# A change to a kernel

A Trainium2 kernel in raw Bass. Each change is traced through the code before it is run; then its result is given, and at the end why.

## The inputs

From the reference program:

~~~python
kernel_name = 'mk_adj_resnorm_d2_adj_r2_90cfc2'
~~~

The reference program's inputs, by name, type and shape:

~~~text
x: float32 [4096, 128]
adj: float32 [4096, 4096]
L0_gnn_x2: float32 [4096, 128]
L0_gnn_eps1: float32 [1]
L0_gnn_eps2: float32 [1]
L0_gnn_W1: float32 [3, 128, 128]
L0_gnn_b1: float32 [3, 128]
L0_gnn_W2: float32 [3, 128, 128]
L0_gnn_b2: float32 [3, 128]
L0_gnn_Wm: float32 [128, 256]
L0_gnn_bm: float32 [128]
L1_gnn_gcn_w: float32 [128, 128]
L1_gnn_gcn_b: float32 [128]
L1_gnn_ln_g: float32 [128]
L1_gnn_ln_b: float32 [128]
L1_gnn_w_in: float32 [128, 512]
L1_gnn_conv_w: float32 [256, 4]
L1_gnn_conv_b: float32 [256]
L1_gnn_w_xp: float32 [256, 40]
L1_gnn_w_dt: float32 [8, 256]
L1_gnn_b_dt: float32 [256]
L1_gnn_A_log: float32 [256, 16]
L1_gnn_D_skip: float32 [256]
L1_gnn_w_out: float32 [256, 128]
~~~

## The kernel

This version passes the check below. Parts that the changes do not touch are left out, as marked.

~~~python
from contextlib import ExitStack
import concourse.bass as bass
from concourse import mybir
F32 = mybir.dt.float32
F32R = mybir.dt.float32r
ALU = mybir.AluOpType
ACT = mybir.ActivationFunctionType
P = 128
N = 4096
D = 128
TILE = 512
TILES = N // TILE
KB = N // P
CH = 4
CHUNKS = KB // CH
CHC = CH * TILE
Q = 4
GROUPS = TILE // 32
RG = TILE // P
LAYERS = 3
DI = 256
H = 2
S = 16
R = 8
TAPS = 4
EPS = 1e-5
def wait(eng, sem, value):
    if not isinstance(value, int) or value > 0:
        eng.wait_ge(sem, value)
AT = dict(pool_rs=5, pool_tail_rs=13, dve_dt=14, act_hn=5, act_hT=6, act_silu=11, act_bc=13,
# ... lines 31 to 33 left out
FILL = (1, 1, 6, 1, 0, 0, 0, 9, 8)
CONV = (0, 0, 0, 0, 0, 0, 0, 4, 4, 0, 0, 0, 0, 0, 0, 0)
PLAN = (2, 4, 1, 2, 3, 3, 3, 0, 0, 0, 0, 2, 3, 3, 3, 3)
AHEAD = sum(PLAN[AT['pe_gcn']:])
C_IN_O = (0, 2, 4, 6)
POOL = (1, 2, 3, 4, 5, 6, 7, 9, 11, 13, 15)
IN_BANK = (1, 2, 3, 4, 5, 6)
CARRIED = tuple(k for k in range(S) if k not in IN_BANK)
B_LOADS = ((1, 2), (3, 4), (5, 6), (7, 9), (11, 13), (15,))
B_LOAD_AT = {3: 2, 5: 3, 8: 4, 11: 5}
POOL_AFTER = {n: 2 if n <= 7 else 3 for n in POOL}
SUM_AFTER = 3
LATE = (S - 2, S - 1)
def gnn_mamba(nc, x, adj, x2, eps1, eps2, W1, b1, W2, b2, Wm, bm, gcn_w, gcn_b, ln_g, ln_b, w_in, conv_w,
              conv_b, w_xp, w_dt, b_dt, A_log, D_skip, w_out, out):
    POOL_B = POOL
    ctx = ExitStack()
    with ctx:
        def sem(name):
            return ctx.enter_context(nc.semaphore(name))
        def sb(name, shape, dt=F32, stack=ctx):
            return stack.enter_context(nc.sbuf_tensor(name, shape, dt))
        adjT = nc.dram_tensor("adjT", ((TILES - 1) * CHUNKS * P, CHC), F32, kind="Internal").ap()
        b_dram = nc.dram_tensor("b_dram", (2 * S, TILE), F32, kind="Internal").ap()
        mid = nc.dram_tensor("mid", (N, D), F32, kind="Internal").ap()
# ... lines 59 to 98 left out
        A = ExitStack()
# ... lines 100 to 103 left out
        NROWS = 4
# ... lines 105 to 115 left out
        B = ExitStack()
        NADJ = 4
# ... lines 118 to 132 left out
        NDA, NPR, NHS = 4, 4, 4
        LAG = 4
# ... lines 135 to 146 left out
        yT = ctx.enter_context(nc.psum_tensor("yT", [P, 2 * TILE], F32))
        turned0 = at + adjc + at
        bank = [yT[:, 0:TILE], yT[:, TILE:]]
        bank += [ctx.enter_context(nc.psum_tensor(f"bank{i}", [P, TILE], F32)) for i in range(2, 8)]
# ... lines 151 to 153 left out
        accB, M0, M1 = bank[7], bank[2], bank[3]
        O = bank[4][:, :].rearrange("p (g d) -> p g d", g=RG)
# ... lines 156 to 159 left out
        XP = 4
# ... lines 161 to 190 left out
        conv_summed, z_product = sem("conv_summed"), sem("z_product")
        u_ready, gate_ready = sem("u_ready"), sem("gate_ready")
        bcdt_product, bcdt_high, bcdt_low = sem("bcdt_product"), sem("bcdt_high"), sem("bcdt_low")
        dt_product = sem("dt_product")
        sp_abs_relu = sem("sp_abs_relu")
        sp_exp, sp_one_plus, sp_log = sem("sp_exp"), sem("sp_one_plus"), sem("sp_log")
        sp_error, sp_corrected, dt_ready = sem("sp_error"), sem("sp_corrected"), sem("dt_ready")
        dtu_ready = sem("dtu_ready")
        B_spread, C_spread = sem("B_spread"), sem("C_spread")
# ... lines 200 to 202 left out
        half_scanned = sem("half_scanned")
        dA_ready, start_set = sem("dA_ready"), sem("start_set")
        dBu_by_dve, dBu_by_pool = sem("dBu_by_dve"), sem("dBu_by_pool")
        scanned, state_kept = sem("scanned"), sem("state_kept")
        C_multiplied, summed = sem("C_multiplied"), sem("summed")
        skip_ready, y_turned, y_ready = sem("skip_ready"), sem("y_turned"), sem("y_ready")
        y_gated, projected = sem("y_gated"), sem("projected")
        last_summed = sem("last_summed")
        last_gated, last_projected = sem("last_gated"), sem("last_projected")
        o_mean, o_squares, o_var_eps, o_inv_dev = sem("o_mean"), sem("o_squares"), sem("o_var_eps"), sem("o_inv_dev")
        o_stats, o_mean_var = sem("o_stats"), sem("o_mean_var")
        o_mean_scaled, o_normed = sem("o_mean_scaled"), sem("o_normed")
        out_stored = sem("out_stored")
        last_stored = [sem(f"last_stored{k}") for k in range(2)]
        zeroed, selectors_ready, w_dt_parts = sem("zeroed"), sem("selectors_ready"), sem("w_dt_parts")
        WLOADS = 32
        XB = KB // XP
        def nB(n):
            return sum(1 for k in POOL_B if k < n)
        NPB = len(POOL_B)
        NVB = S - NPB
        turns = {5: [("B", 0), ("C", 1), ("C", 3), ("C", 5), ("C", 7), ("C", 8), ("B", 12), ("C", 11), ("C", 12), ("C", 14)],
                 6: [("B", 8), ("B", 10), ("C", 9), ("C", 10), ("B", 14), ("C", 13), ("C", 15)]}
        bank_of = {it: k for k in turns for it in turns[k]}
        dA_bank = {1: M1, 2: bank[6], 3: M1, 4: bank[6], 5: bank[6], 6: bank[6]}
        def spread_bank(kind, n):
            return bank[4] if kind == "C" and n in C_IN_O else bank[bank_of[kind, n]]
        def dve_slot(n, par):
            return (n - nB(n) + NVB * par) % 2
        def pool_slot(n, par):
            return (nB(n) + NPB * par) % 2
        def dBu(n, par):
            return dBuP[pool_slot(n, par)] if n in POOL_B else dBuV[dve_slot(n, par)]
        LAST = TILES - 1
        last_dA = ((M0, M1), (bank[7], bank[6]))
        in_bank5 = [k for k in range(S - 1) if k not in C_IN_O]
        def last_spread(n):
            return bank[4] if n in C_IN_O else M0 if n == S - 1 else bank[5]
        def last_B(n):
            i = n - 1 if n < 5 else n - 5
            return (b_sb[i // 2] if n < 5 else adjc[i // CH])[:, i % (2 if n < 5 else CH):i % (2 if n < 5 else CH) + 1, :]
        def last_dBu(n):
            return (dBuV[1], dBuP[1], dBuV[0], dBuP[0])[n % 4]
        def wait_low(eng, it, c):
            if c < 0:
                it, c = it - 1, c + CHUNKS
            if isinstance(it, int) and it <= 0:
                wait(eng, chunk_low, c + 1 if it == 0 else 0)
            elif c == 0:
                eng.wait_ge(low_by_pool, it)
            else:
                eng.wait_ge(chunk_low, (CHUNKS - 1) * it + c + 1)
        def stage_a_over(eng):
            eng.wait_ge(engines_through, 3)
            eng.wait_ge(ax1_summed, 1)
        block = ctx.enter_context(nc.Block())
        def load_rows(eng, quads, it, c):
            for q in quads:
                src = adj[bass.ds(it * TILE, TILE), TILE * c + P * q:TILE * c + P * q + P].rearrange("(g i) c -> i g c", g=GROUPS)
                eng.dma_start(rows[c % NROWS][32 * q:32 * q + 32, :, :], src).then_inc(rows_in[c % NROWS], 16)
        def load_x(eng, src, k, part):
            tiles = slice(XB // CH * part, XB // CH * (part + 1))
            eng.dma_start(xs[k][:, XB * part:XB * (part + 1), :].rearrange("p (t m) d -> p t (m d)", m=CH),
                          src.rearrange("(t p m) d -> p t (m d)", p=P, m=CH)[:, tiles]).then_inc(x_in[2 * part + k], 16)
        @block.sync
        def _(sp):
# ... lines 269 to 274 left out
            def stage_a(it, store):
                for c in range(CHUNKS):
                    sp.wait_ge(chunk_turned, CHUNKS * it + c + 1)
                    if store:
                        sp.dma_start(adjT[bass.ds(((it - 1) * CHUNKS + c) * P, P), :],
                                     at[c % 2][:, :, :].rearrange("p m t -> p (m t)")).then_inc(chunk_stored[c % 2], 16)
                    after = it + (c + NROWS) // CHUNKS
                    load_rows(sp, (0, 1), 0 if isinstance(after, int) and after == TILES else after, (c + NROWS) % CHUNKS)
                    if not store and c in (0, 2):
                        load_x(sp, x, 0, 2 + c // 2)
# ... lines 285 to 296 left out
            def load_adj(a, chunks):
                for c in chunks:
                    if isinstance(a, int) and a == 1 and c < NADJ:
                        sp.wait_ge(chunk_multiplied, CHUNKS * TILES + c + 3)
                    wait(sp, adjT_multiplied, CHUNKS * (a - 1) + c - NADJ + 1)
                    sp.dma_start(adjc[c % NADJ][:, :, :].rearrange("p m t -> p (m t)"),
                                 adjT[bass.ds(((a - 1) * CHUNKS + c) * P, P), :]).then_inc(adjT_in[c % NADJ], 16)
            def load_res(b, par):
                wait(sp, projected, b - 1)
                sp.dma_start(res[par][:, :, :], mid[bass.ds(b * TILE, TILE), :].rearrange("(g p) d -> p g d", g=RG))\
                    .then_inc(x1_tile_in[par], 16)
            def store(b):
                sp.wait_ge(o_normed, RG * (b + 1))
                sp.dma_start(out[bass.ds(b * TILE, TILE), :].rearrange("(g p) d -> p g d", g=RG), o_n[:, :, :])\
                    .then_inc(out_stored, 16)
            def window(b, par, tail, adj_):
                load_res(b, par)
                if adj_:
                    load_adj(b + 2, range(CHUNKS))
                if tail:
                    store(b - 1)
# ... lines 318 to 333 left out
        def _(pool):
# ... lines 335 to 338 left out
            def load(dst, src):
                loads.append(dst)
                pool.dma_start(dst, src).then_inc(weights_in, 16)
# ... lines 342 to 370 left out
            def x_lo(part):
                blocks = slice(XB * part, XB * (part + 1))
                for k in range(2):
                    pool.wait_ge(x_high, 2 * part + k + 1)
                    pool.wait_ge(chunk_low, 2 * part - 1 + k)
                    nc.gpsimd.tensor_tensor(xl[k][:, blocks, :], xs[k][:, blocks, :], xh[k][:, blocks, :], ALU.subtract)\
                        .then_inc(x_low_by_pool, 1)
# ... lines 378 to 393 left out
            def load_res(it, par):
                pool.dma_start(res[par][:, :, :], x[bass.ds(it * TILE, TILE), :].rearrange("(g p) d -> p g d", g=RG))\
                    .then_inc(x_tile_in, 16)
            def norm(it):
                pool.wait_ge(a_var_eps, it + 1)
                nc.gpsimd.tensor_tensor(rs[:, :], ve[:, :], neg_half[:, :], ALU.pow).then_inc(a_inv_dev, 1)
                pool.wait_ge(a_inv_dev, it + 1)
                nc.gpsimd.tensor_tensor(nb[:, :], mr[:, :], rs[:, :], ALU.mult).then_inc(a_mean_scaled, 1)
                pool.wait_ge(x1_normed, RG * (it + 1))
                pool.dma_start(mid[bass.ds(it * TILE, TILE), :].rearrange("(g p) d -> p g d", g=RG), xn[:, :, :])\
                    .then_inc(x1_stored, 16)
                pool.wait_ge(x1_stored, 16 * it + 16)
                pool.dma_start(xm[:, bass.ds(it * CH, CH), :].rearrange("p m d -> p (m d)"),
                               mid[bass.ds(it * TILE, TILE), :].rearrange("(p m) d -> p (m d)", m=CH)).then_inc(x1_in, 16)
            def low_first(it):
                n = CHUNKS * it
                pool.wait_ge(chunk_high, n + 1)
                pool.wait_ge(chunk_multiplied, n - 1)
                nc.gpsimd.tensor_tensor(al[0][:, :], at[0][:, :, :].rearrange("p m t -> p (m t)"), ah[0][:, :], ALU.subtract)\
                    .then_inc(low_by_pool, 1)
# ... lines 414 to 430 left out
            def front_rs(a):
                pool.wait_ge(f_var_eps, a + 1)
                nc.gpsimd.tensor_tensor(rs[:, :], ve[:, :], neg_half[:, :], ALU.pow).then_inc(f_inv_dev, 1)
                pool.wait_ge(f_inv_dev, a + 1)
                nc.gpsimd.tensor_tensor(nb[:, :], mr[:, :], rs[:, :], ALU.mult).then_inc(f_mean_scaled, 1)
            def tail_rs(b):
                pool.wait_ge(o_var_eps, b + 1)
                nc.gpsimd.tensor_tensor(rs2[:, :], ve2[:, :], neg_half[:, :], ALU.pow).then_inc(o_inv_dev, 1)
                pool.wait_ge(o_inv_dev, b + 1)
                nc.gpsimd.tensor_tensor(nb2[:, :], mr2[:, :], rs2[:, :], ALU.mult).then_inc(o_mean_scaled, 1)
            def window(b, par, tail, front):
                for n in range(S):
                    if n in POOL_B:
# ... lines 444 to 454 left out
            def window_last():
                for n in range(1, S):
                    if n < 5:
                        pool.wait_ge(b_in[(n - 1) // 2], 16 * (len(B_LOADS) // 2 * LAST + 1))
                    else:
                        pool.wait_ge(last_b_in[(n - 5) // CH], 16)
                    pool.wait_ge(dtu_ready, LAST + 1)
                    pool.wait_ge(scanned, S * LAST + n - 3)
                    nc.gpsimd.tensor_tensor(last_dBu(n)[:, :, 1:], dtu[1][:, :, :], last_B(n).to_broadcast([P, H, TILE]),
                                            ALU.mult).then_inc(dBu_by_pool, 1)
                    if n == AT['pool_tail_rs']:
                        tail_rs(LAST - 1)
# ... lines 467 to 479 left out
        def _(act):
# ... lines 481 to 484 left out
            def x_hi(part):
                blocks = slice(XB * part, XB * (part + 1))
                for k in range(2):
                    act.wait_ge(x_in[2 * part + k], 16)
                    nc.scalar.activation(xh[k][:, blocks, :], xs[k][:, blocks, :], ACT.Copy).then_inc(x_high, 1)
            def hi(it, c):
                n = CHUNKS * it + c
                act.wait_ge(chunk_turned, n + 1)
                wait(act, chunk_multiplied, n - 1)
                nc.scalar.activation(ah[c % 2][:, :], at[c % 2][:, :, :].rearrange("p m t -> p (m t)"), ACT.Copy)\
                    .then_inc(chunk_high, 1)
            def first(it):
                for k in range(2):
                    act.wait_ge(ax_summed[k], it + 1)
                    nc.scalar.activation(hid[k][0][:, :], acc[k][:, :], ACT.Identity, scale=eps_sb[:, k:k + 1])\
                        .then_inc(layer_in[k], 1)
            def layer(it, l):
                for k in range(2):
                    act.wait_ge(layer_product, 2 * (LAYERS * it + l) + k + 1)
                    nc.scalar.activation(hid[k][l + 1][:, :], lay[k][:, :], ACT.Relu, bias=bias_sb[:, k, l:l + 1])\
                        .then_inc(layer_out, 1)
            def norm_apply(it):
                act.wait_ge(a_mean_scaled, it + 1)
                wait(act, x1_stored, 16 * it)
                for q in range(RG):
                    nc.scalar.activation(xn[:, q, :], ysum[:, q, :], ACT.Identity, bias=nb[:, q:q + 1], scale=rs[:, q:q + 1])\
                        .then_inc(x1_normed, 1)
# ... lines 512 to 561 left out
            def front_ax(a):
                act.wait_ge(ax1_summed, a + 1)
                wait(act, gcn_product, a)
                nc.scalar.activation(axT[:, :], accB[:, :], ACT.Copy).then_inc(ax1_ready, 1)
            def front_relu(a):
                act.wait_ge(gcn_product, a + 1)
                nc.scalar.activation(gT[:, :], M0[:, :], ACT.Relu, bias=gcn_b_sb[:, :]).then_inc(gcn_relu, 1)
            def front_stats(a):
                act.wait_ge(g_turned, a + 1)
# ... lines 571 to 581 left out
            def front_hn(a):
                act.wait_ge(f_mean_scaled, a + 1)
                wait(act, h_turned, a)
                for q in range(RG):
                    nc.scalar.activation(hn[:, q, :], M0g[:, q, :], ACT.Identity, bias=nb[:, q:q + 1],
                                         scale=rs[:, q:q + 1]).then_inc(f_normed, 1)
            def front_hT(a):
                act.wait_ge(h_turned, a + 1)
                wait(act, z_product, H * a)
                nc.scalar.activation(hT[:, 0:TAPS - 1], hT[:, TILE:TILE + TAPS - 1], ACT.Copy).then_inc(history_kept, 1)
                act.wait_ge(history_kept, a + 1)
                nc.scalar.activation(hT[:, TAPS - 1:], M1[:, :], ACT.Identity, bias=ln_b_sb[:, :], scale=ln_g_sb[:, :])\
                    .then_inc(h_ready, 1)
            def front_silu(a, par):
                front_u(a, par)
                front_gate(a, par)
            def front_u(a, par):
                wait(act, y_gated, a - 1)
                for h, m in enumerate((M0, M1)):
                    act.wait_ge(conv_summed, H * a + h + 1)
                    nc.scalar.activation(u[par][:, h, :], m[:, :], ACT.Silu, bias=conv_b_sb[:, h:h + 1]).then_inc(u_ready, 1)
            def front_gate(a, par):
                for h, m in enumerate((M0, M1)):
                    act.wait_ge(z_product, H * a + h + 1)
                    nc.scalar.activation(sz[par][:, 2 * h:2 * h + 2, :].rearrange("p q d -> p (q d)"), m[:, :], ACT.Silu)\
                        .then_inc(gate_ready, 1)
                act.preload_act_table_set("natural_log_exp_and_others")
            def front_bc(a, par, m=M0):
                act.wait_ge(bcdt_product, a + 1)
                wait(act, C_spread, S * (a - 1))
                nc.scalar.activation(bc[par][:, :], m[:, :], ACT.Copy).then_inc(bcdt_high, 1)
                nc.scalar.activation(b_rows[:, :], m[0:S, :], ACT.Copy).then_inc(b_rows_ready, 1)
                act.wait_ge(b_rows_ready, a + 1)
                act.dma_start(b_dram[S * par:S * par + S, :], b_rows[:, :]).then_inc(b_stored, 16)
            def front_sp(a, par, step, ms=(M1, M0)):
                if step == 0:
                    act.wait_ge(dt_product, H * (a + 1))
                    wait(act, dt_ready, a)
                    for h, m in enumerate(ms):
                        nc.scalar.activation(sp_a[:, h, :], m[:, :], ACT.Abs, bias=b_dt_sb[:, h:h + 1]).then_inc(sp_abs_relu, 1)
                        nc.scalar.activation(sp_r[:, h, :], m[:, :], ACT.Relu, bias=b_dt_sb[:, h:h + 1]).then_inc(sp_abs_relu, 1)
                else:
                    act.wait_ge(sp_abs_relu, 4 * a + 4)
                    nc.scalar.activation(sp_a[:, :, :], sp_a[:, :, :], ACT.Exp, scale=-1.0).then_inc(sp_exp, 1)
                    act.wait_ge(sp_exp, a + 1)
# ... lines 627 to 629 left out
            def skip_term(b, par):
                wait(act, summed, S * (b - 1) + 1)
                for h in range(H):
                    nc.scalar.activation(skip[:, h, :], u[par][:, h, :], ACT.Copy, scale=D_sb[:, h:h + 1])\
                        .then_inc(skip_ready, 1)
            def tail_copy(b):
                for h in range(H):
                    act.wait_ge(y_turned, H * b + h + 1)
                    if h == 0:
                        wait(act, projected, b)
                    nc.scalar.activation(y[:, h, :], bank[h], ACT.Copy).then_inc(y_ready, 1)
            def load_B(b, par, load):
                if load == 0:
                    act.wait_ge(b_stored, 16 * (b + 1))
                wait(act, dBu_by_pool, NPB * b + (2 * load - 2 if load > 1 else load - 1))
                states = B_LOADS[load]
                k = states[0]
                rows_ = b_dram[S * par:S * par + S, :]
                if states[-1] - k == 2:
                    rows_ = rows_.rearrange("(k two) t -> two k t", two=2)[1][k // 2:k // 2 + 2, :]
                else:
                    rows_ = rows_[k:k + len(states), :]
                act.dma_start(b_sb[load % 2][:, 0:len(states), :], rows_.partition_broadcast(P)).then_inc(b_in[load % 2], 16)
            def load_B_rest():
                act.wait_ge(adjT_multiplied, CHUNKS * LAST)
                for j in range(3):
                    many = min(CH, S - 5 - CH * j)
                    act.dma_start(adjc[j][:, 0:many, :], b_dram[S + 5 + CH * j:S + 5 + CH * j + many, :].partition_broadcast(P))\
                        .then_inc(last_b_in[j], 16)
            def window_last():
                for n in range(S):
                    k = n - LAG
                    if k < 0:
                        act.wait_ge(scanned, S * LAST + k + 1)
                        nc.scalar.activation(state[:, k % S, :], hs[k % NHS][:, :, TILE], ACT.Copy)\
                            .then_inc(state_kept, 1)
                    if n == 0:
                        act.wait_ge(dt_ready, LAST + 1)
                    elif n == 1:
                        act.wait_ge(C_multiplied, S * LAST)
                    else:
                        act.wait_ge(scanned, S * LAST + n - 1)
                    for h in range(H):
                        nc.scalar.activation(last_dA[n % 2][h][:, :], dt_[1][:, h, :], ACT.Exp, scale=A_sb[:, h, n:n + 1])\
                            .then_inc(dA_ready, 1)
                    if n == AT['act_skip']:
                        skip_term(LAST, 1)
                    if n == 3:
                        tail_copy(LAST - 1)
                    if n == AT['act_ts']:
                        tail_stats(LAST - 1)
                    if n == AT['act_tail']:
                        tail_norm(LAST - 1)
            def window(b, par, tail, front):
                for n in range(S):
                    k = n - LAG
                    if k >= 0 or tail:
                        act.wait_ge(scanned, S * b + k + 1)
                        nc.scalar.activation(state[:, k % S, :], hs[k % NHS][:, :, TILE], ACT.Copy)\
                            .then_inc(state_kept, 1)
                    if n < S:
                        if n == 0:
                            act.wait_ge(dt_ready, b + 1)
                        wait(act, scanned, S * b + n - NDA + 1)
                        if n == 2:
                            wait(act, C_multiplied, S * b)
                        elif n == 3:
                            act.wait_ge(half_scanned, len(IN_BANK) * b + 1)
# ... lines 698 to 703 left out
                    for k in range(first, S if n == S - 1 else min(first + 1, S - 1)):
                        if k not in CARRIED:
                            continue
                        same = [j for j in range(-S, k) if (j % S in POOL_B) == (k in POOL_B)]
# ... lines 708 to 758 left out
            def tail_norm(b):
                act.wait_ge(o_mean_scaled, b + 1)
                wait(act, out_stored, 16 * b)
                for q in range(RG):
                    nc.scalar.activation(o_n[:, q, :], O[:, q, :], ACT.Identity, bias=nb2[:, q:q + 1],
                                         scale=rs2[:, q:q + 1]).then_inc(o_normed, 1)
# ... lines 765 to 796 left out
        def _(dve):
            def x_lo(part):
                blocks = slice(XB * part, XB * (part + 1))
                for k in range(2):
                    dve.wait_ge(x_high, 2 * part + k + 1)
                    nc.vector.tensor_tensor(xl[k][:, blocks, :], xs[k][:, blocks, :], xh[k][:, blocks, :], ALU.subtract)\
                        .then_inc(x_low, 1)
# ... lines 804 to 820 left out
            def lo(it, c):
                n = CHUNKS * it + c
                dve.wait_ge(chunk_high, n + 1)
                wait(dve, chunk_multiplied, n - 1)
                nc.vector.tensor_tensor(al[c % 2][:, :], at[c % 2][:, :, :].rearrange("p m t -> p (m t)"),
                                        ah[c % 2][:, :], ALU.subtract).then_inc(chunk_low, 1)
# ... lines 827 to 867 left out
            def weights_kept():
                for k in range(2):
                    dve.wait_ge(weights_turned, 4 * (k + 1))
                    nc.vector.tensor_copy(w_T[:, 4 * k:4 * k + 4, :].rearrange("p a b -> p (a b)"), bank[5 + k][:, :])\
                        .then_inc(weights_T_ready, 1)
# ... lines 873 to 881 left out
            for h in range(H):
                dve.wait_ge(w_taps_turned, TAPS * (h + 1))
                nc.vector.tensor_copy(w_cv_sb[:, h, :, :].rearrange("p a b -> p (a b)"), bank[5 + h][:, :]).then_inc(w_taps_ready, 1)
            transpose(TILES, 2)
            norm_stats(TILES - 1)
# ... lines 887 to 891 left out
            def front_g(a):
# ... lines 893 to 903 left out
                nc.vector.tensor_scalar(ve[:, :], mv[:, :, 1], EPS, 0.0, ALU.add, ALU.add).then_inc(f_var_eps, 1)
            def front_bclo(a, par, m=M0):
                dve.wait_ge(bcdt_high, a + 1)
                low = slice(4 * S, P)
                nc.vector.tensor_tensor(bc[par][low, :], m[low, :], bc[par][low, :], ALU.subtract).then_inc(bcdt_low, 1)
            def front_spd(a, par):
                dve.wait_ge(sp_one_plus, a + 1)
                nc.vector.scalar_tensor_tensor(sp_a[:, :, :], dtu[par][:, :, :], -1.0, sp_a[:, :, :], ALU.add, ALU.subtract)\
                    .then_inc(sp_error, 1)
            def front_dt(a, par, step):
                if step == 0:
                    dve.wait_ge(sp_error, a + 1)
                    nc.vector.tensor_tensor(sp_r[:, :, :], sp_r[:, :, :], sp_a[:, :, :], ALU.subtract).then_inc(sp_corrected, 1)
                elif step == 1:
                    dve.wait_ge(sp_corrected, a + 1)
                    dve.wait_ge(sp_log, a + 1)
                    nc.vector.tensor_tensor(dt_[par][:, :, :], dt_[par][:, :, :], sp_r[:, :, :], ALU.add).then_inc(dt_ready, 1)
                else:
                    dve.wait_ge(dt_ready, a + 1)
                    nc.vector.tensor_tensor(dtu[par][:, :, :], dt_[par][:, :, :], u[par][:, :, :], ALU.mult).then_inc(dtu_ready, 1)
            def tail_gate(b, par):
                dve.wait_ge(summed, S * (b + 1))
                dve.wait_ge(gate_ready, 2 * b + 2)
                nc.vector.tensor_tensor(yg[:, :, :].rearrange("p q d -> p (q d)"), yT[:, :],
                                        sz[par][:, :, :].rearrange("p q d -> p (q d)"), ALU.mult).then_inc(y_gated, 1)
            def last_gate():
                dve.wait_ge(gate_ready, 2 * TILES)
                for j in range(2):
                    dve.wait_ge(last_summed, j + 1)
                    nc.vector.tensor_tensor(yg[:, 2 * j:2 * j + 2, :].rearrange("p q d -> p (q d)"), yT[:, TILE * j:TILE * j + TILE],
                                            sz[1][:, 2 * j:2 * j + 2, :].rearrange("p q d -> p (q d)"), ALU.mult)\
                        .then_inc(last_gated, 1)
            def tail_stats(b):
# ... lines 937 to 947 left out
                nc.vector.tensor_scalar(ve2[:, :], mv2[:, :, 1], EPS, 0.0, ALU.add, ALU.add).then_inc(o_var_eps, 1)
            def window(b, par, tail, front):
                for n in range(S + 2):
                    if n < S and n not in POOL_B:
                        dve.wait_ge(B_spread, NVB * b + n - nB(n) + 1)
                        if n == 0:
                            dve.wait_ge(dtu_ready, b + 1)
                        wait(dve, scanned, S * b + n - 1)
                        nc.vector.tensor_tensor(dBuV[dve_slot(n, par)][:, :, 1:], dtu[par][:, :, :],
                                                spread_bank("B", n)[:, :].unsqueeze(1).to_broadcast([P, H, TILE]), ALU.mult)\
                            .then_inc(dBu_by_dve, 1)
                    k = n - 1
                    if 0 <= k < S:
# ... lines 961 to 963 left out
                        else:
                            dve.wait_ge(dBu_by_dve, NVB * b + k - nB(k) + 1)
                        wait(dve, state_kept, S * b + k - NHS + 1)
                        wait(dve, C_multiplied, S * b + k - NHS + 1)
                        if k in IN_BANK:
                            last = nc.vector.tensor_tensor_scan(hs[k % NHS][:, 0, 1:], dA_bank[k][:, :], dBu(k, par)[:, 0, 1:],
# ... lines 970 to 979 left out
                    if k >= 0:
# ... lines 981 to 983 left out
                        nc.vector.tensor_tensor(pr[k % NPR][:, :, :], hs[k % NHS][:, :, 1:],
                                                spread_bank("C", k)[:, :].unsqueeze(1).to_broadcast([P, H, TILE]), ALU.mult)\
                            .then_inc(C_multiplied, 1)
                    if tail and n == AT['dve_gate']:
                        tail_gate(b - 1, 1 - par)
# ... lines 989 to 995 left out
            def window_last():
                for n in range(S + 2):
                    if n == 0:
                        dve.wait_ge(B_spread, NVB * LAST + 1)
                        dve.wait_ge(dtu_ready, LAST + 1)
                        nc.vector.tensor_tensor(last_dBu(0)[:, :, 1:], dtu[1][:, :, :],
                                                spread_bank("B", 0)[:, :].unsqueeze(1).to_broadcast([P, H, TILE]), ALU.mult)\
                            .then_inc(dBu_by_dve, 1)
                    k = n - 1
                    if 0 <= k < S:
                        if k == 0:
                            dve.wait_ge(dBu_by_dve, NVB * LAST + 1)
                        else:
                            dve.wait_ge(dBu_by_pool, NPB * LAST + k)
                        dve.wait_ge(state_kept, S * (LAST - 1) + max(k + 1, min(S, S + k - NHS + 1)))
                        dve.wait_ge(C_multiplied, S * LAST + k - NHS + 1)
                        for h in range(H):
                            dve.wait_ge(dA_ready, H * (S * LAST + k) + h + 1)
# ... lines 1014 to 1017 left out
                    if k >= 0:
# ... lines 1019 to 1021 left out
                        nc.vector.tensor_tensor(pr[k % NPR][:, :, :], hs[k % NHS][:, :, 1:],
                                                last_spread(k)[:, :].unsqueeze(1).to_broadcast([P, H, TILE]), ALU.mult)\
                            .then_inc(C_multiplied, 1)
                    if n == AT['dve_gate']:
                        tail_gate(LAST - 1, 0)
# ... lines 1027 to 1045 left out
        def _(pe):
# ... lines 1047 to 1072 left out
            def layer(it, l):
                for k in range(2):
                    if l == 0:
                        pe.wait_ge(layer_in[k], it + 1)
                        pe.wait_ge(weights_T_ready, 2)
                    else:
                        pe.wait_ge(layer_out, 2 * (LAYERS * it + l - 1) + k + 1)
                    mm(lay[k][:, :], w_T[:, LAYERS * k + l, :], hid[k][l][:, :], start=True, stop=True).then_inc(layer_product, 1)
            def merge(it):
                pe.wait_ge(layer_out, 2 * LAYERS * (it + 1))
                for q in range(RG):
                    for k in range(2):
                        last = mm(mrg[:, q, :], hid[k][LAYERS][:, P * q:P * q + P], w_T[:, 2 * LAYERS + k, :],
                                  start=(k == 0), stop=(k == 1))
                last.then_inc(stacks_merged, 1)
            def weights():
                pe.wait_ge(weights_in, 16 * WLOADS)
                pe.wait_ge(consts_set, 4)
                for j in range(2 * LAYERS + 2):
                    nc.tensor.transpose(bank[5 + j // 4][:, D * (j % 4):D * (j % 4) + D], w_nat[:, j, :], ident[:, :])\
                        .then_inc(weights_turned, 1)
                for h in range(H):
                    nc.tensor.transpose(bank[7][:, P * h:P * h + P], w_in_sb[:, P * h:P * h + P], ident[:, :]).then_inc(w_in_turned, 1)
            def stage_a(it, mlp):
                for c in range(CHUNKS):
                    chunk(it, c)
                    if mlp and c in (0, 2, 4):
                        layer(it - 1, c // 2)
                    if mlp and c == 6:
                        merge(it - 1)
                    if not mlp and c == CHUNKS - 2:
                        weights()
# ... lines 1105 to 1109 left out
            for h in range(H):
                for k in range(TAPS):
                    nc.tensor.transpose(bank[5 + h][:, P * k:P * k + P], w_nat[:, TAPS * h + k, :], ident[:, :])\
                        .then_inc(w_taps_turned, 1)
            def adj_tile0(blocks):
                for b in blocks:
                    c, m = b // CH, b % CH
                    if m == 0:
                        pe.wait_ge(chunk_turned, CHUNKS * TILES + c + 1)
                        pe.wait_ge(x1_in, 16 * (c + 1))
                    last = mm(accB[:, :], xm[:, b, :], turned0[c][:, m, :], start=(b == 0), stop=(b == KB - 1))
                    if b == KB - 1:
                        last.then_inc(ax1_summed, 1)
                    elif m == CH - 1:
                        last.then_inc(chunk_multiplied, 1)
            adj_tile0(range(1))
            for l in range(LAYERS):
                layer(TILES - 1, l)
                adj_tile0(range(l + 1, l + 2))
            merge(TILES - 1)
            adj_tile0(range(LAYERS + 1, KB))
            def adj_blocks(a, b0, b1):
                for b in range(b0, b1):
                    c, m = b // CH, b % CH
                    if m == 0:
                        pe.wait_ge(adjT_in[c % NADJ], 16 * (CHUNKS // NADJ * (a - 1) + c // NADJ + 1))
                    if b == 0:
                        wait(pe, ax1_ready, a)
                    last = mm(accB[:, :], xm[:, b, :], adjc[c % NADJ][:, m, :], start=(b == 0), stop=(b == KB - 1))
                    if b == KB - 1:
                        last.then_inc(ax1_summed, 1)
                        pe.wait_ge(ax1_summed, a + 1)
                        pe.sem_inc(adjT_multiplied, 1)
                    elif m == CH - 1:
                        last.then_inc(adjT_multiplied, 1)
            def front_gcn(a):
                pe.wait_ge(ax1_ready, a + 1)
                wait(pe, sp_abs_relu, 4 * a)
                mm(M0[:, :], gcn_w_sb[:, :], axT[:, :], start=True, stop=True).then_inc(gcn_product, 1)
            def front_gtr(a):
                pe.wait_ge(gcn_relu, a + 1)
                for q in range(RG):
                    last = nc.tensor.transpose(M0g[:, q, :], gT[:, P * q:P * q + P], ident[:, :])
                last.then_inc(g_turned, 1)
            def front_tr(a):
                pe.wait_ge(f_normed, RG * (a + 1))
                wait(pe, half_scanned, len(IN_BANK) * (a - 1) + 3)
                for q in range(RG):
                    last = nc.tensor.transpose(M1[:, P * q:P * q + P], hn[:, q, :], ident[:, :])
                last.then_inc(h_turned, 1)
            def front_xc(a, j0, j1):
                for j in range(j0, j1):
                    h, k = j // TAPS, j % TAPS
                    if j == 0:
                        pe.wait_ge(h_ready, a + 1)
                    last = mm((M0, M1)[h][:, :], w_cv_sb[:, h, k, :], hT[:, k:k + TILE], start=(k == 0), stop=(k == TAPS - 1))
                    if k == TAPS - 1:
                        last.then_inc(conv_summed, 1)
            def front_z(a, h):
                m = (M0, M1)[h]
                pe.wait_ge(u_ready, H * a + h + 1)
                for j in range(2):
                    q = 2 * h + j
                    last = mm(m[:, DI * j:DI * j + DI], hT[:, TAPS - 1 + P * q:TAPS - 1 + P * q + P], w_in_sb[:, DI:],
                              start=True, stop=True)
                last.then_inc(z_product, 1)
            def front_dbc(a, par, m=M0):
                if not (isinstance(a, int) and a == 0):
                    pe.wait_ge(gate_ready, 2 * a + 2)
                for h in range(H):
                    pe.wait_ge(u_ready, H * a + h + 1)
                    last = mm(m[:, :], w_xp_sb[:, h, :], u[par][:, h, :], start=(h == 0), stop=(h == 1))
                last.then_inc(bcdt_product, 1)
            def front_dtp(a, par, ms=(M1, M0)):
                pe.wait_ge(bcdt_low, a + 1)
                pe.wait_ge(b_rows_ready, a + 1)
                for h, m in enumerate(ms):
                    mm(m[:, :], w_dth[:, P * h:P * h + P], bc[par][:, :], start=True, stop=False)
                    mm(m[:, :], w_dtl[:, P * h:P * h + P], bc[par][:, :], start=False, stop=True).then_inc(dt_product, 1)
            def bank_free(b, kind, n):
                turn = turns[bank_of[kind, n]]
                i = turn.index((kind, n))
                if (kind, n) == ("B", 8):
                    pe.wait_ge(half_scanned, len(IN_BANK) * (b + 1))
                (k, m), bb = turn[i - 1], b if i >= 1 else b - 1
                if k == "B":
                    wait(pe, dBu_by_dve, NVB * bb + m - nB(m) + 1)
                else:
                    wait(pe, C_multiplied, S * bb + m + 1)
            def spread_B(b, n, par):
                if n == 0:
                    pe.wait_ge(bcdt_low, b + 1)
                bank_free(b, "B", n)
                mm(spread_bank("B", n)[:, :], sel[:, n:n + 1].to_broadcast([P, P]), bc[par][:, :], start=True, stop=True).then_inc(B_spread, 1)
            def spread_C(b, n, par):
                if n not in C_IN_O:
                    bank_free(b, "C", n)
                elif n == C_IN_O[0]:
                    wait(pe, o_normed, RG * (b - 1))
                else:
                    pe.wait_ge(C_multiplied, S * b + C_IN_O[C_IN_O.index(n) - 1] + 1)
                mm(spread_bank("C", n)[:, :], sel[:, S + n:S + n + 1].to_broadcast([P, P]), bc[par][:, :], start=True, stop=True).then_inc(C_spread, 1)
            def last_spread_C(n):
                if n == S - 1:
                    pe.wait_ge(scanned, S * LAST + S - 1)
                elif n == C_IN_O[0]:
                    pe.wait_ge(o_normed, RG * (LAST - 1))
                elif n in C_IN_O:
                    pe.wait_ge(C_multiplied, S * LAST + C_IN_O[C_IN_O.index(n) - 1] + 1)
                elif n == in_bank5[0]:
                    pe.wait_ge(dBu_by_dve, NVB * LAST + 1)
                    pe.wait_ge(C_multiplied, S * LAST)
                else:
                    pe.wait_ge(C_multiplied, S * LAST + in_bank5[in_bank5.index(n) - 1] + 1)
                mm(last_spread(n)[:, :], sel[:, S + n:S + n + 1].to_broadcast([P, P]), bc[1][:, :], start=True, stop=True).then_inc(C_spread, 1)
            def add_turned(src, h, first=False, last=False):
                for q in range(RG):
                    m = mm(yT[:, DI * q + P * h:DI * q + P * h + P], src[:, h, P * q:P * q + P], ident[:, :], is_transpose=True,
                           start=first and h == 0 and q % 2 == 0, stop=last and h == 1 and q % 2 == 1)
                return m
            def sum_skip(b):
                pe.wait_ge(skip_ready, H * (b + 1))
                wait(pe, y_ready, H * b)
                for h in range(H):
                    add_turned(skip, h, first=True)
            def sum_state(b, n):
                pe.wait_ge(C_multiplied, S * b + n + 1)
                for h in range(H):
                    last = add_turned(pr[n % NPR], h, last=n == S - 1)
                last.then_inc(summed, 1)
            def tail_turn(b):
                pe.wait_ge(y_gated, b + 1)
                for h in range(H):
                    for q in range(RG):
                        last = nc.tensor.transpose(bank[h][:, P * q:P * q + P], yg[:, q, P * h:P * h + P], ident[:, :])
                    last.then_inc(y_turned, 1)
            def tail_out(b, par, groups, then):
                if groups[0] == 0:
                    pe.wait_ge(y_ready, H * (b + 1))
                    wait(pe, o_normed, RG * b)
                    if then:
                        pe.wait_ge(C_multiplied, S * (b + 1) + C_IN_O[-1] + 1)
                    pe.wait_ge(x1_tile_in[par], 8 * (b - par) + 16)
                for q in groups:
                    mm(O[:, q, :], ident[:, :], res[par][:, q, :], start=True, stop=False)
                    for h in range(H):
                        last = mm(O[:, q, :], y[:, h, P * q:P * q + P], w_out_sb[:, h, :], start=False, stop=(h == 1))
                if groups[-1] == RG - 1:
                    last.then_inc(projected, 1)
            def adj_step(b, n, front, adj_):
                m = AT['pe_gcn']
                if n < m and front:
                    adj_blocks(b + 1, AHEAD + sum(PLAN[:n]), AHEAD + sum(PLAN[:n + 1]))
                if n >= m and adj_:
                    adj_blocks(b + 2, sum(PLAN[m:n]), sum(PLAN[m:n + 1]))
            def window(b, par, tail, front, adj_):
                for n in range(S + 1):
                    if front and n + 1 < S and n + 1 not in POOL_B:
                        spread_B(b, n + 1, par)
                    if tail and n == 0:
                        for k in LATE:
                            sum_state(b - 1, k)
                    if front and n == AT['pe_gcn']:
                        front_gcn(b + 1)
                    if front and n == AT['pe_gtr']:
                        front_gtr(b + 1)
                    if n == AT['pe_tr']:
                        adj_step(b, n, front, adj_)
                        if front:
                            front_tr(b + 1)
                    if n == SUM_AFTER:
                        sum_skip(b)
                    if n >= SUM_AFTER:
                        sum_state(b, n - SUM_AFTER)
                    if tail and 0 <= n - AT['pe_out'] < 2:
                        half = RG // 2 * (n - AT['pe_out'])
                        tail_out(b - 1, 1 - par, range(half, half + RG // 2), True)
                    if n < S and n != AT['pe_tr']:
                        adj_step(b, n, front, adj_)
                    if front:
                        front_xc(b + 1, sum(CONV[:n]), sum(CONV[:n + 1]))
                        if n == AT['pe_z']:
                            front_z(b + 1, 0)
                            front_z(b + 1, 1)
                        if n == AT['pe_dbc']:
                            front_dbc(b + 1, 1 - par)
                        if n == AT['pe_dt']:
                            front_dtp(b + 1, 1 - par)
                    if tail and n == AT['pe_turn']:
                        tail_turn(b - 1)
                    if n > 0 and front:
                        spread_C(b, n - 1, par)
                    elif n > 0:
                        last_spread_C(n - 1)
                    if front and n == S:
                        spread_B(b + 1, 0, 1 - par)
            pe.wait_ge(w_taps_ready, H)
            pe.wait_ge(w_dt_parts, 2)
            def fill(k):
                adj_blocks(1, sum(FILL[:k]), sum(FILL[:k + 1]))
# ... lines 1310 to 1317 left out
            front_xc(0, TAPS, H * TAPS)
            front_dbc(0, 0, bank[6])
            front_z(0, 0)
            front_z(0, 1)
# ... lines 1322 to 1326 left out
            fill(8)
            pe.wait_ge(sp_abs_relu, 4)
            window(0, 0, False, True, True)
            window(1, 1, True, True, True)
# ... lines 1331 to 1335 left out
            for k in LATE:
                pe.wait_ge(C_multiplied, S * (TILES - 1) + k + 1)
                for j in range(2):
                    for h in range(H):
# ... lines 1340 to 1346 left out
            pe.wait_ge(o_normed, RG * (TILES - 1))
            pe.wait_ge(C_multiplied, S * TILES)
            pe.wait_ge(x1_tile_in[1], 8 * (TILES - 2) + 16)
            for q in range(RG):
# ... lines 1351 to 1364 left out
_INS = ['x', 'adj', 'L0_gnn_x2', 'L0_gnn_eps1', 'L0_gnn_eps2', 'L0_gnn_W1', 'L0_gnn_b1', 'L0_gnn_W2', 'L0_gnn_b2',
# ... lines 1366 to 1368 left out
def kernel(**inputs):
# ... lines 1370 to 1375 left out
    for name in _INS:
        a = np.ascontiguousarray(inputs[name])
        arrays[f"in_{name}"] = a
        args.append(nc.dram_tensor(f"in_{name}", a.shape, _mybir.dt.from_np(a.dtype), kind="ExternalInput").ap())
    out = nc.dram_tensor("out", (4096, 128), _mybir.dt.float32, kind="ExternalOutput").ap()
# ... lines 1381 to 1384 left out
~~~

## The check

Each version is built for the chip and then run in the instruction-level simulator with its race detector on. The run must end, and the outputs must be finite and agree with the reference within bounds. A version can fail by a data race, a semaphore race, a deadlock, NaN or inf, wrong values, a read of memory that it has not written, or a refusal by the build. The simulator fills memory that was never written with NaN and refuses most reads of bytes that still belong to an earlier tile.

## Change 1, to the kernel above

~~~diff
--- before.py
+++ after.py
@@ -221,12 +221,12 @@
             return sum(1 for k in POOL_B if k < n)
         NPB = len(POOL_B)
         NVB = S - NPB
-        turns = {5: [("B", 0), ("C", 1), ("C", 3), ("C", 5), ("C", 7), ("C", 8), ("B", 12), ("C", 11), ("C", 12), ("C", 14)],
+        turns = {5: [("C", 1), ("C", 3), ("C", 5), ("C", 7), ("C", 8), ("B", 12), ("C", 11), ("C", 12), ("C", 14)],
                  6: [("B", 8), ("B", 10), ("C", 9), ("C", 10), ("B", 14), ("C", 13), ("C", 15)]}
         bank_of = {it: k for k in turns for it in turns[k]}
         dA_bank = {1: M1, 2: bank[6], 3: M1, 4: bank[6], 5: bank[6], 6: bank[6]}
         def spread_bank(kind, n):
-            return bank[4] if kind == "C" and n in C_IN_O else bank[bank_of[kind, n]]
+            return M0 if (kind, n) == ("B", 0) else bank[4] if kind == "C" and n in C_IN_O else bank[bank_of[kind, n]]
         def dve_slot(n, par):
             return (n - nB(n) + NVB * par) % 2
         def pool_slot(n, par):
@@ -1145,6 +1145,8 @@
             def front_gcn(a):
                 pe.wait_ge(ax1_ready, a + 1)
                 wait(pe, sp_abs_relu, 4 * a)
+                if not isinstance(a, int) or a:
+                    pe.wait_ge(dBu_by_dve, NVB * (a - 1) + 1)
                 mm(M0[:, :], gcn_w_sb[:, :], axT[:, :], start=True, stop=True).then_inc(gcn_product, 1)
             def front_gtr(a):
                 pe.wait_ge(gcn_relu, a + 1)
@@ -1199,7 +1201,12 @@
             def spread_B(b, n, par):
                 if n == 0:
                     pe.wait_ge(bcdt_low, b + 1)
-                bank_free(b, "B", n)
+                    if isinstance(b, int) and b == 0:
+                        pe.wait_ge(gate_ready, 2)
+                    else:
+                        pe.wait_ge(sp_abs_relu, 4 * b + 4)
+                else:
+                    bank_free(b, "B", n)
                 mm(spread_bank("B", n)[:, :], sel[:, n:n + 1].to_broadcast([P, P]), bc[par][:, :], start=True, stop=True).then_inc(B_spread, 1)
             def spread_C(b, n, par):
                 if n not in C_IN_O:
@@ -1266,6 +1273,8 @@
                 for n in range(S + 1):
                     if front and n + 1 < S and n + 1 not in POOL_B:
                         spread_B(b, n + 1, par)
+                    if n == 0:
+                        adj_step(b, n, front, adj_)
                     if tail and n == 0:
                         for k in LATE:
                             sum_state(b - 1, k)
@@ -1278,13 +1287,14 @@
                         if front:
                             front_tr(b + 1)
                     if n == SUM_AFTER:
+                        adj_step(b, n, front, adj_)
                         sum_skip(b)
                     if n >= SUM_AFTER:
                         sum_state(b, n - SUM_AFTER)
                     if tail and 0 <= n - AT['pe_out'] < 2:
                         half = RG // 2 * (n - AT['pe_out'])
                         tail_out(b - 1, 1 - par, range(half, half + RG // 2), True)
-                    if n < S and n != AT['pe_tr']:
+                    if n < S and n not in (0, SUM_AFTER, AT['pe_tr']):
                         adj_step(b, n, front, adj_)
                     if front:
                         front_xc(b + 1, sum(CONV[:n]), sum(CONV[:n + 1]))
~~~

### Trace

1. The diff, in order.
   - `turns[5]` loses ("B", 0), so bank 5 now starts with ("C", 1).
   - `spread_bank("B", 0)` becomes `M0`, which is `bank[2]`.
   - `front_gcn(a)` gains a wait on `dBu_by_dve` for NVB*(a-1)+1 when a is not the integer 0.
   - `spread_B` for n = 0 waits on `gate_ready` 2 (b = 0) or `sp_abs_relu` 4b+4, and no longer calls `bank_free`.
   - The PE `window` calls `adj_step` earlier at n = 0 (before the LATE sums) and at n = 3 (before `sum_skip`), and drops those trips from the later call.

2. Bank 5 turn order. `bank_free(b, "C", 1)` now has i = 0, so it takes `turn[-1]` = ("C", 14) with bb = b-1 and waits for `C_multiplied` at 16(b-1)+15. For b = 0 that is -1, so `wait` skips it. For b = 1 it is 15, and for b = 6 it is 95. C14's multiply is the last reader of bank 5 in the previous window, so C1's overwrite is covered. At b = 0, `pe.wait_ge(w_taps_ready, H)` closes the weight transposes in banks 5 and 6, and `pe.wait_ge(sp_abs_relu, 4)` stands before `window(0, ...)`. The entries after C1 keep their predecessors. This place holds.

3. Is M0 free when B0 is written for b ≥ 1? `spread_B(b + 1, 0, 1 - par)` comes at n = S of window b. In that window M0 takes the gcn product, the g transposes, conv half 0, z half 0, `front_dbc`, and the h = 1 product of `front_dtp`, since `ms=(M1, M0)`. The last readers are the Abs and Relu of h = 1. They bring `sp_abs_relu` to 4(b+1)+4, which is exactly the new wait: 8 for tile 1, 32 for tile 7. The earlier readers `front_bc`, the b_rows copy and `front_bclo` are closed by `bcdt_low` and by the `b_rows_ready` wait in `front_dtp`. So the PE write follows every earlier M0 reader.

4. For b = 0 the prologue call itself lies in left-out lines. `front_dbc(0, 0, bank[6])` uses bank 6, and `front_z(0, 0)` fills M0, whose reader `front_gate` raises `gate_ready`. The value 2 needs both halves, so the z use of M0 is closed. Which banks the prologue `front_dtp` uses is not printed, so nothing is concluded there.

5. Is M0 overwritten before DVE reads B0 in an ordinary window? NPB = 11 and NVB = 5, with DVE states 0, 8, 10, 12, 14. In window b the B0 read raises `dBu_by_dve` to 5b+1. The next writer is `front_gcn(b + 1)`, whose new wait is 5b+1: 1 in window 0, 16 in window 3, 31 in window 6. The wait is exact. ACT's in-bank dA in these windows goes to M1 or bank 6 according to `dA_bank`, never to M0. The wait makes no cycle, because the DVE read needs only `B_spread` (issued at the end of the prior window), `dtu_ready` and earlier scans.

6. Does the n = S wait on `sp_abs_relu` lock up? `spread_C(b, 15)` precedes it on PE, so DVE can finish window b. ACT's Abs and Relu need `dt_product`, which PE issued earlier, and `dt_ready` of the previous tile. Nothing printed ahead of them on ACT needs B0 of tile b+1. No cycle shows.

7. The moved `adj_step` calls. At n = 0 the blocks are AHEAD to AHEAD+2, and at n = 3 the plan gives 2 more. They use only `accB`, `adjc` and `xm`. The SP loads behind them wait on `adjT_multiplied` and on `projected` at b-1, which an earlier window delivers. Each n is still called once provided `pe_tr` is neither 0 nor 3; that entry of `AT` is in a left-out line and is not guessed at.

8. The last window is where M0 has another user. `last_dA = ((M0, M1), (bank[7], bank[6]))`, and the diff leaves this line alone. ACT's `window_last` at n = 0 writes `last_dA[0][0]`, that is M0, and then M1:
   `nc.scalar.activation(last_dA[n % 2][h][:, :], dt_[1][:, h, :], ACT.Exp, ...)`.
   DVE's `window_last` at n = 0 reads `spread_bank("B", 0)`, which is now that same M0. Before the change it was bank 5, apart from both.
   Question: does anything make the Exp wait until DVE has taken B0?

9. ACT's waits before that Exp, with LAST = 7. The state copy for k = -4 waits `scanned` ≥ 112-3 = 109, a scan of window 6. Then, for n == 0, `act.wait_ge(dt_ready, LAST + 1)`, that is 8. No wait on `dBu_by_dve` or `B_spread` appears. `dt_ready` 8 is raised by `front_dt` step 1. DVE then runs step 2, which waits for `dt_ready` and raises `dtu_ready`, and only afterwards does the B0 product wait for `B_spread` 36 and `dtu_ready` 8 and read M0. So both of ACT's conditions are met before the DVE read even starts. The DVE read does not wait for `dA_ready` either; only the scan at k = 0 does, later.

10. Can the order come through PE? The M0 write by `spread_B(7, 0)` waits `bcdt_low` 8 and `sp_abs_relu` 32. ACT has passed its own Abs and Relu, but the Exp into M0 waits for nothing that PE raises after the matmul. So the pair PE write and ACT write is unordered as well. ACT's wait at n = 1, `C_multiplied` 112, comes after the n = 0 Exps and does not protect them.

11. Consequence. The Exp of state 0 can land on the B0 broadcast before or while DVE reads it, in the same 512 columns of bank 2 and on all partitions. The Trainium skill's page on PSUM states that two engines on one bank × quadrant at once raise a collision, and that the hardware does not arbitrate. Even with a favourable timing no semaphore orders the accesses, so the race detector has an unordered pair on the same bytes. If ACT goes first, dBu of state 0 uses dA in place of B; if PE goes last, dA of state 0 is lost.

12. The rest of the last window. `last_spread(15)` is M0 too, behind `scanned` 127, which follows the last even-state use of M0 at k = 14. That place is closed.

13. Weighing. Steps 2, 3, 5 and 6 show the ordinary windows properly guarded. The last window lacks any order between ACT's first Exp into M0 and both the B0 matmul and DVE's B0 read. That is present on every schedule, and wrong values would be only its consequence. The forecast is a data race on bank 2 at the start of `window_last`.

Verdict before the run: it fails with a data race (chance of passing: 4 in 100).

### Result

The version failed with a data race.

~~~text
PsumBankConflict: PSUM bank conflict (core 0): Activation WRITE(bank2) and the earlier PE WRITE(bank2) both use PSUM bank 2, partitions 0-31, and nothing orders them: the earlier instruction is PE instruction #3342 and engine Activation is only synchronized with PE instructions through #3323.
Prior Instruction I-7245 :  PE Matmult wait:S[sp_abs_relu]>=32 out=[dt.float32@bank2_set:[[512, 128], [1, 512]]] in=[dt.float32r@bc1_set:[[512, 128], [1, 512]], dt.float32r@sel_set:[[32, 128], [0, 128]]] start_tensor_calc=True stop_tensor_calc=True tile_size=(128, 128) tile_position=(0, 0)  update:S[B_spread]++1
Current Instruction I-2967 : ACT Activation wait:S[dt_ready]>=8 out=[dt.float32@bank2_set:[[512, 128], [1, 512]]] in=[dt.float32@dt1_set:[[1024, 128], [1, 512]], 0, dt.float32@A_sb_set:[[32, 128], [1, 1]], 0] func=ActivationFunctionType.Exp  update:S[dA_ready]++1
~~~

## Trying a fix

Steps 9 and 10 already found this fault. I-7245 is `spread_B(7, 0)` writing `M0` (`sp_abs_relu` >= 32), PE #3342. I-2967 is ACT's first Exp of `window_last` (`dt_ready` >= 8), synchronized only through #3323. That Exp must wait for DVE's B0 read, `dBu_by_dve` 36.

~~~diff
--- before.py
+++ after.py
@@ -666,4 +666,5 @@
                     if n == 0:
                         act.wait_ge(dt_ready, LAST + 1)
+                        act.wait_ge(dBu_by_dve, NVB * LAST + 1)
                     elif n == 1:
                         act.wait_ge(C_multiplied, S * LAST)
~~~

Count 36 comes from DVE's B0 product, which itself waited for `B_spread` 36, so the Exp follows both the matmul and the read; it is also the last increment of `dBu_by_dve`. The state copy that DVE's first scan needs stays ahead of the new wait, and the product needs no `dA_ready` of this window, so no cycle shows. The remaining risk is a hidden later conflict or a dependence in left-out lines. Chance of passing: 88 in 100.

The patched version passed the check.

The pass confirms the wait of the last try and the order it builds, though the patched version was not run on a chip. The patch cures the fault and keeps every line of the change. It gives up an overlap: the last window's first two Exps no longer run beside the B0 matmul and DVE's B0 product. The printed lines show no other place to mend, and the numbers of the try recount.

## Why change 1 failed

The deciding rule is on the Trainium skill's PSUM page: two engines on one bank and quadrant must be kept apart by a semaphore, for the chip does not arbitrate. Before the change B0 lay in bank 5, away from `last_dA`, so the Exp needed no wait on it. A chip would be harmed: the Exp can overwrite B0 before DVE reads it, or be overwritten itself.

The trace in hindsight. Steps 8 to 10 decided it, and they hold; they name the pair in the message. Recounted, 109, 8, 32 and 36 hold, as do 31 for window 6 and 127 for C15. Step 4 left the prologue banks open and step 7 left the `pe_tr` entry open, both because the lines are left out. The patched version keeps those places unchanged and passes, which settles both for the simulator. The second pair of step 9, the Exp against DVE's B0 read, is ordered there by the same wait that orders the first.

To carry over. When a PSUM operand moves to another bank, list every user of that bank in the special last window as well as in the steady loop, and check that the write and the read of the moved data are ordered, by a wait or a chain of waits, against every other engine's access to the same bank and quadrant, before and after.
